# Rescheduling of the expert-gate computation, layer-norm and gate transpose across the steps of the feed-forward phase

A Trainium2 kernel in raw Bass, reviewed for correctness before it was run.

## The reference

~~~python
import numpy as np
import jax
import jax.numpy as jnp
def _softmax(x, axis=-1):
    return jax.nn.softmax(x, axis=axis)
def _gelu(x):
    return jax.nn.gelu(x, approximate=True)
def _silu(x):
    return jax.nn.silu(x)
def _sigmoid(x):
    return jax.nn.sigmoid(x)
def _layernorm(x, axis=-1, eps=1e-05):
    m = jnp.mean(x, axis=axis, keepdims=True)
    v = jnp.var(x, axis=axis, keepdims=True)
    return (x - m) / jnp.sqrt(v + eps)
def _scatter_add(tgt, idx, src, axis=0):
    return tgt.at[idx].add(src)
def _segment_sum(src, seg, n):
    return jax.ops.segment_sum(src, seg, n)
kernel_name = 'mk_macaron_d1_jaxref_r8_edc369'
def setup_inputs(seed: int=0):
    np.random.seed(seed)
    _w = jnp.asarray
    def _L0_attn_setup():
        import jax, jax.numpy as jnp
        import numpy as np
        D_MODEL = 128
        NUM_HEADS = 16
        B, S = (1, 512)
        key = jax.random.key(seed)
        kx, kq, kk, kv, ko = jax.random.split(key, 5)
        std = (1.0 / D_MODEL) ** 0.5
        def trunc(k):
            return std * jax.random.truncated_normal(k, -3.0, 3.0, (D_MODEL, D_MODEL), dtype=jnp.float32)
        return {'x': jax.random.normal(kx, (B, S, D_MODEL), dtype=jnp.float32), 'W_Q': trunc(kq), 'W_K': trunc(kk), 'W_V': trunc(kv), 'W_O': trunc(ko)}
    _L0_attn_in = _L0_attn_setup()
    def _L0_ffn_setup():
        import jax, jax.numpy as jnp
        import numpy as np
        NUM_EXPERTS = 8
        TOP_K = 2
        def _swiglu(x, w1, w2, w3):
            return jax.nn.silu(x @ w1) * (x @ w3) @ w2
        key = jax.random.key(seed)
        ks = jax.random.split(key, 9)
        B, S, D, H, E = (1, 128, 128, 128, NUM_EXPERTS)
        std = 0.02
        return {'x': jax.random.normal(ks[0], (B, S, D), jnp.float32), 'router_w': jax.random.normal(ks[1], (D, E), jnp.float32) * std, 'expert_bias': jnp.zeros((E,), jnp.float32), 'w1': jax.random.normal(ks[2], (E, D, H), jnp.float32) * std, 'w2': jax.random.normal(ks[3], (E, H, D), jnp.float32) * std, 'w3': jax.random.normal(ks[4], (E, D, H), jnp.float32) * std, 'sw1': jax.random.normal(ks[5], (D, H), jnp.float32) * std, 'sw2': jax.random.normal(ks[6], (H, D), jnp.float32) * std, 'sw3': jax.random.normal(ks[7], (D, H), jnp.float32) * std}
    _L0_ffn_in = _L0_ffn_setup()
    _d = {'L0_attn_x': _L0_attn_in['x'], 'L0_attn_W_Q': _L0_attn_in['W_Q'], 'L0_attn_W_K': _L0_attn_in['W_K'], 'L0_attn_W_V': _L0_attn_in['W_V'], 'L0_attn_W_O': _L0_attn_in['W_O'], 'L0_ffn_router_w': _L0_ffn_in['router_w'], 'L0_ffn_expert_bias': _L0_ffn_in['expert_bias'], 'L0_ffn_w1': _L0_ffn_in['w1'], 'L0_ffn_w2': _L0_ffn_in['w2'], 'L0_ffn_w3': _L0_ffn_in['w3'], 'L0_ffn_sw1': _L0_ffn_in['sw1'], 'L0_ffn_sw2': _L0_ffn_in['sw2'], 'L0_ffn_sw3': _L0_ffn_in['sw3']}
    _x0 = _d['L0_attn_x']
    _d['L0_attn_x'] = jax.random.normal(jax.random.fold_in(jax.random.key(seed), 1), (32, 256, 128), dtype=_x0.dtype)
    del _x0
    return _d
def reference(L0_attn_x, L0_attn_W_Q, L0_attn_W_K, L0_attn_W_V, L0_attn_W_O, L0_ffn_router_w, L0_ffn_expert_bias, L0_ffn_w1, L0_ffn_w2, L0_ffn_w3, L0_ffn_sw1, L0_ffn_sw2, L0_ffn_sw3):
    def _L0_attn_ref(x, W_Q, W_K, W_V, W_O):
        import jax, jax.numpy as jnp
        import numpy as np
        D_MODEL = 128
        NUM_HEADS = 16
        B, S = (1, 512)
        Bx, Sx, Dm = x.shape
        H = NUM_HEADS
        d_attn = Dm // H
        Q = x @ W_Q.T
        K = x @ W_K.T
        V = x @ W_V.T
        Q = Q.reshape(Bx, Sx, H, d_attn).transpose(0, 2, 1, 3)
        K = K.reshape(Bx, Sx, H, d_attn).transpose(0, 2, 1, 3)
        V = V.reshape(Bx, Sx, H, d_attn).transpose(0, 2, 1, 3)
        scale = 1.0 / jnp.sqrt(jnp.asarray(d_attn, dtype=x.dtype))
        attn = jnp.einsum('bhqd,bhkd->bhqk', Q, K) * scale
        causal = jnp.tril(jnp.ones((Sx, Sx), dtype=bool))
        attn = jnp.where(causal, attn, jnp.asarray(-jnp.inf, dtype=attn.dtype))
        probs = jax.nn.softmax(attn, axis=-1)
        y = jnp.einsum('bhqk,bhkd->bhqd', probs, V)
        y = y.transpose(0, 2, 1, 3).reshape(Bx, Sx, Dm)
        return y @ W_O.T
    def _L0_ffn_ref(x, router_w, expert_bias, w1, w2, w3, sw1, sw2, sw3):
        import jax, jax.numpy as jnp
        import numpy as np
        NUM_EXPERTS = 8
        TOP_K = 2
        def _swiglu(x, w1, w2, w3):
            return jax.nn.silu(x @ w1) * (x @ w3) @ w2
        B, S, D = x.shape
        E, K = (NUM_EXPERTS, TOP_K)
        N = B * S
        x_flat = x.reshape(N, D)
        logits = x_flat @ router_w
        scores = jax.nn.softmax(logits.astype(jnp.float32), axis=-1)
        _, sel = jax.lax.top_k(scores + expert_bias[None, :], K)
        top_scores = jnp.take_along_axis(scores, sel, axis=-1)
        flat_exp = sel.reshape(-1)
        order = jnp.argsort(flat_exp)
        exp_sorted = flat_exp[order]
        routed_input = x_flat[order // K]
        routed_output = jnp.zeros_like(routed_input)
        for e in range(E):
            mask = (exp_sorted == e)[:, None]
            y_e = _swiglu(routed_input, w1[e], w2[e], w3[e])
            routed_output = routed_output + jnp.where(mask, y_e, 0.0)
        unsorted = jnp.zeros((N * K, D), routed_output.dtype).at[order].set(routed_output)
        unsorted = unsorted.reshape(N, K, D)
        out_experts = jnp.einsum('nk,nkd->nd', top_scores, unsorted)
        shared_out = _swiglu(x_flat, sw1, sw2, sw3)
        return (shared_out + out_experts).reshape(B, S, D)
    x = L0_attn_x
    x = x + 0.5 * _L0_ffn_ref(_layernorm(x, axis=-1), L0_ffn_router_w, L0_ffn_expert_bias, L0_ffn_w1, L0_ffn_w2, L0_ffn_w3, L0_ffn_sw1, L0_ffn_sw2, L0_ffn_sw3)
    x = x + _L0_attn_ref(_layernorm(x, axis=-1), L0_attn_W_Q, L0_attn_W_K, L0_attn_W_V, L0_attn_W_O)
    x = x + 0.5 * _L0_ffn_ref(_layernorm(x, axis=-1), L0_ffn_router_w, L0_ffn_expert_bias, L0_ffn_w1, L0_ffn_w2, L0_ffn_w3, L0_ffn_sw1, L0_ffn_sw2, L0_ffn_sw3)
    return x
_drawn_inputs = setup_inputs
def setup_inputs(seed=0):
    import zlib
    import numpy as np
    out = dict(_drawn_inputs(seed))
    spreads = {'L0_ffn_expert_bias': (0.0, 0.8)}
    factors = {'L0_ffn_router_w': 8.0,
     'L0_ffn_w1': 8.0,
     'L0_ffn_w2': 8.0,
     'L0_ffn_w3': 8.0,
     'L0_ffn_sw1': 8.0,
     'L0_ffn_sw2': 8.0,
     'L0_ffn_sw3': 8.0}
    for name, (base, spread) in spreads.items():
        noise = np.random.default_rng([zlib.crc32(name.encode()), seed]).standard_normal(out[name].shape)
        drawn = base * np.exp(spread * noise) if base else spread * noise
        out[name] = jnp.asarray(drawn.astype(out[name].dtype))
    for name, factor in factors.items():
        out[name] = (out[name] * factor).astype(out[name].dtype)
    return out
~~~

## The kernel before

This version passed the check below.

Parts that the change does not touch are left out, as marked.

~~~python
from contextlib import ExitStack
import concourse.bass as bass
from concourse import mybir
ALU = mybir.AluOpType
ACT = mybir.ActivationFunctionType
AX = mybir.AxisListType
F32 = mybir.dt.float32
F16 = mybir.dt.float16
BF16 = mybir.dt.bfloat16
P = 128
SEQ = 256
TILES = 4
CHUNK = TILES * P
CHUNKS = 32 * SEQ // CHUNK
EXPERTS = 8
STEPS = EXPERTS + 1
LAG = 3
LN_EPS = 1e-5
HEADS = 16
HEAD = P // HEADS
GROUPS = 4
ROWS = P // GROUPS
MAX_ROW = 3 * HEAD
SCALE = float(HEAD) ** -0.5
UNITS = 4
FAR = 1e30
GATE_PARTS = (0, 2, 7, 12, 17, 20)
GATE_STEPS = GATE_PARTS[-1]
DMA = 16
def run_pairs(eng, chunk):
    chunk(0, 0)
    chunk(1, 1)
    with eng.Fori(1, CHUNKS // 2 - 1) as pair:
        chunk(pair * 2, 0)
        chunk(pair * 2 + 1, 1)
    chunk(CHUNKS - 2, 0)
    chunk(CHUNKS - 1, 1)
def is_first(c):
    return isinstance(c, int) and c == 0
def is_last(c):
    return isinstance(c, int) and c == CHUNKS - 1
def exists(c):
    return not isinstance(c, int) or 0 <= c < CHUNKS
def wait_count(eng, sem, value):
    if not isinstance(value, int) or value > 0:
        eng.wait_ge(sem, value)
LN_STEPS = 2 * TILES
def norm_stats(dve, nc, c, x, buf, step, scaled):
    base = c * LN_STEPS
    wait_count(dve, scaled, c)
    for t in range(TILES):
        nc.vector.bn_stats(buf["stats"][:, t, :], x[:, c * TILES + t, :]).then_inc(step, 1)
    dve.wait_ge(step, base + TILES)
    nc.vector.memset(buf["spare"][:, :], 0.0)
    for t in range(TILES):
        nc.vector.bn_aggr(buf["moments"][:, t, :], buf["stats"][:, t, :]).then_inc(step, 1)
def norm_root(pool, nc, c, buf, step, rooted):
    pool.wait_ge(step, (c + 1) * LN_STEPS)
    nc.gpsimd.tensor_tensor(buf["var_eps"][:, :], buf["moments"][:, :, 1], buf["eps"][:, :], ALU.add).then_inc(rooted, 1)
    pool.wait_ge(rooted, 2 * c + 1)
    nc.gpsimd.tensor_tensor(buf["rstd"][:, :], buf["var_eps"][:, :], buf["power"][:, :], ALU.pow).then_inc(rooted, 1)
def norm_scale(dve, nc, c, x, buf, rooted, scaled):
    dve.wait_ge(rooted, 2 * c + 2)
    for t in range(TILES):
        last = nc.vector.tensor_scalar(buf["xn"][:, t, :], x[:, c * TILES + t, :], buf["moments"][:, t, 0:1],
                                       buf["rstd"][:, t:t + 1], ALU.subtract, ALU.mult)
    last.then_inc(scaled, 1)
def ffn_phase(nc, x, consts, w, phase, x_dram, out):
    with ExitStack() as ctx:
        def sb(name, shape, dt):
            return ctx.enter_context(nc.sbuf_tensor(f"{name}_{phase}", shape, dt))
        def bank(name):
            return ctx.enter_context(nc.psum_tensor(f"{name}_{phase}", [P, CHUNK], F32))
        def sem(name):
            return ctx.enter_context(nc.semaphore(f"{name}_{phase}"))
# ... lines 76 to 90 left out
        yt = sb("yt", [P, CHUNK], F32)
        gate_t = [sb(f"gate_t{s}", [2 * EXPERTS, CHUNK], F16) for s in range(2)]
        g = {n: sb(n, [P, TILES, EXPERTS], F32) for n in
             ("shifted", "expd", "score", "biased", "hit", "rank", "first", "rest", "second", "gate")}
        top = {n: sb(n, [P, TILES], F32) for n in ("peak", "total", "inverse", "best1", "who1", "best2", "who2")}
        gate_parts = sb("gate_parts", [P, TILES, 2 * EXPERTS], F16)
        a_bank = [bank(f"a{s}") for s in range(2)]
        b_bank = [bank(f"b{s}") for s in range(2)]
        gate_bank, y_bank, t_bank, r_bank = bank("gate_b"), bank("y_b"), bank("t_b"), bank("r_b")
        logits = r_bank[:, 0:TILES * EXPERTS].rearrange("p (t e) -> p t e", e=EXPERTS)
        gate_tp = r_bank[0:2 * EXPERTS, 256:512].bitcast(F16)
        ln_rooted = sem("ln_rooted")
        x_loaded = [sem(f"x_loaded{s}") for s in range(2)]
        ln_step, ln_done, xt_done, xhi_done, xlo_done = (
            sem(n) for n in ("ln_step", "ln_done", "xt_done", "xhi_done", "xlo_done"))
        logits_done, gate_step, expd_done, gates_done, gate_tp_done, gate_t_done = (
            sem(n) for n in ("logits_done", "gate_step", "expd_done", "gates_done", "gate_tp_done", "gate_t_done"))
        a_done, b_done, silu_done, prod_done, gate_b_done, h_done = (
            sem(n) for n in ("a_done", "b_done", "silu_done", "prod_done", "gate_b_done", "h_done"))
        hhi_done, hlo_done, w2_done, yt_done, y_tok_done, x_added, stored = (
            sem(n) for n in ("hhi_done", "hlo_done", "w2_done", "yt_done", "y_tok_done", "x_added", "stored"))
        block = ctx.enter_context(nc.Block())
        @block.sync
        def _(sp):
            if x_dram is not None:
                src = x_dram.rearrange("(c p) d -> p c d", p=P)
                for c in range(CHUNKS):
                    wait_count(sp, x_loaded[c % 2], c // 2 * DMA)
                    sp.dma_start(x[:, c * TILES:(c + 1) * TILES, :],
                                 src[:, c * TILES:(c + 1) * TILES, :]).then_inc(x_loaded[c % 2], DMA)
            if out is not None:
                dst = out.rearrange("(c p) d -> p c d", p=P)
                with sp.Fori(0, CHUNKS) as c:
# ... lines 124 to 128 left out
        def _(dve):
            def norm(c, slot):
                if x_dram is not None:
                    dve.wait_ge(x_loaded[slot], ((c - slot) // 2 + 1) * DMA if isinstance(c, int)
                                else (c - slot) * (DMA // 2) + DMA)
                norm_stats(dve, nc, c, x, buf, ln_step, ln_done)
            def scale(c):
                wait_count(dve, xt_done, c)
                norm_scale(dve, nc, c, x, buf, ln_rooted, ln_done)
            def split_x(c, slot):
                dve.wait_ge(xhi_done, c + 1)
                nc.vector.tensor_tensor(xt_lo[slot][:, :], t_bank[:, :], xt_hi[slot][:, :],
                                        ALU.subtract).then_inc(xlo_done, 1)
            def gates(c, part):
                first, last = GATE_PARTS[part], GATE_PARTS[part + 1]
                if part > 0:
                    dve.wait_ge(gate_step, c * GATE_STEPS + first)
                done = [first]
                def then(ins):
                    done[0] += 1
                    ins.then_inc(gate_step, 1)
                    if done[0] < last:
                        dve.wait_ge(gate_step, c * GATE_STEPS + done[0])
                def wide(v):
                    return v[:, :].unsqueeze(2).to_broadcast([P, TILES, EXPERTS])
                bias = consts["bias"][:, :].unsqueeze(1).to_broadcast([P, TILES, EXPERTS])
                order = consts["order"][:, :].unsqueeze(1).to_broadcast([P, TILES, EXPERTS])
                if part == 0:
                    dve.wait_ge(logits_done, c + 1)
                    then(nc.vector.tensor_reduce(top["peak"][:, :], logits, AX.X, ALU.max))
                    then(nc.vector.tensor_tensor(g["shifted"][:, :, :], logits, wide(top["peak"]), ALU.subtract))
                if part == 1:
                    dve.wait_ge(expd_done, c + 1)
                    then(nc.vector.tensor_reduce(top["total"][:, :], g["expd"][:, :, :], AX.X, ALU.add))
                    then(nc.vector.reciprocal(top["inverse"][:, :], top["total"][:, :]))
                    then(nc.vector.tensor_tensor(g["score"][:, :, :], g["expd"][:, :, :], wide(top["inverse"]),
                                                 ALU.mult))
                    then(nc.vector.tensor_tensor(g["biased"][:, :, :], g["score"][:, :, :], bias, ALU.add))
                    then(nc.vector.tensor_reduce(top["best1"][:, :], g["biased"][:, :, :], AX.X, ALU.max))
                if part == 2:
                    then(nc.vector.tensor_tensor(g["hit"][:, :, :], g["biased"][:, :, :], wide(top["best1"]),
                                                 ALU.is_equal))
                    then(nc.vector.tensor_tensor(g["rank"][:, :, :], g["hit"][:, :, :], order, ALU.mult))
                    then(nc.vector.tensor_reduce(top["who1"][:, :], g["rank"][:, :, :], AX.X, ALU.max))
                    then(nc.vector.tensor_tensor(g["first"][:, :, :], g["rank"][:, :, :], wide(top["who1"]),
                                                 ALU.is_equal))
                    then(nc.vector.scalar_tensor_tensor(g["rest"][:, :, :], g["first"][:, :, :], -FAR,
                                                        g["biased"][:, :, :], ALU.mult, ALU.add))
                if part == 3:
                    then(nc.vector.tensor_reduce(top["best2"][:, :], g["rest"][:, :, :], AX.X, ALU.max))
                    then(nc.vector.tensor_tensor(g["hit"][:, :, :], g["rest"][:, :, :], wide(top["best2"]),
                                                 ALU.is_equal))
                    then(nc.vector.tensor_tensor(g["rank"][:, :, :], g["hit"][:, :, :], order, ALU.mult))
                    then(nc.vector.tensor_reduce(top["who2"][:, :], g["rank"][:, :, :], AX.X, ALU.max))
                    then(nc.vector.tensor_tensor(g["second"][:, :, :], g["rank"][:, :, :], wide(top["who2"]),
                                                 ALU.is_equal))
                if part == 4:
                    then(nc.vector.tensor_tensor(g["hit"][:, :, :], g["first"][:, :, :], g["second"][:, :, :],
                                                 ALU.add))
                    then(nc.vector.tensor_tensor(g["gate"][:, :, :], g["hit"][:, :, :], g["score"][:, :, :],
                                                 ALU.mult))
                    wait_count(dve, gate_tp_done, c)
                    then(nc.vector.tensor_copy(gate_parts[:, :, 0:EXPERTS], g["gate"][:, :, :]))
                    dve.wait_ge(gate_step, c * GATE_STEPS + done[0])
                    nc.vector.tensor_tensor(gate_parts[:, :, EXPERTS:2 * EXPERTS], g["gate"][:, :, :],
                                            gate_parts[:, :, 0:EXPERTS], ALU.subtract).then_inc(gates_done, 1)
                assert done[0] == last
            def swiglu(c, slot, e):
                n, k = c * STEPS + e, (slot + e) % 2
                dve.wait_ge(silu_done, n + 1)
                dve.wait_ge(b_done, n + 1)
                wait_count(dve, hhi_done, n - 2)
                wait_count(dve, hlo_done, n - 2)
                if e == 0:
                    nc.vector.tensor_tensor(h[e % 3][:, :], silu[k][:, :], b_bank[k][:, :], ALU.mult).then_inc(prod_done, 1)
                    return
                gated = c * EXPERTS + e - 1
                wait_count(dve, h_done, gated)
                nc.vector.tensor_tensor(prod[:, :], silu[k][:, :], b_bank[k][:, :], ALU.mult).then_inc(prod_done, 1)
                dve.wait_ge(prod_done, n + 1)
                dve.wait_ge(gate_b_done, gated + 1)
                nc.vector.tensor_tensor(h[e % 3][:, :], prod[:, :], gate_bank[:, :], ALU.mult).then_inc(h_done, 1)
            def residual(c):
                dve.wait_ge(y_tok_done, c + 1)
                nc.vector.tensor_tensor(x[:, bass.ds(c * TILES, TILES), :], x[:, bass.ds(c * TILES, TILES), :],
                                        t_bank[:, :].rearrange("p (t d) -> p t d", d=P), ALU.add).then_inc(x_added, 1)
            def chunk(c, slot):
                for e in range(STEPS):
                    swiglu(c, slot, e)
                    if e == 0 and not is_last(c):
                        split_x(c + 1, 1 - slot)
                    if e in (2, 3, 4, 5, 6) and not is_last(c):
                        gates(c + 1, e - 2)
                    if e == 5 and not is_first(c):
                        residual(c - 1)
                    if e == 6 and exists(c + 2):
                        norm(c + 2, slot)
                    if e == 7 and exists(c + 2):
                        scale(c + 2)
            norm(0, 0)
            scale(0)
            split_x(0, 0)
            norm(1, 1)
            scale(1)
            for part in range(len(GATE_PARTS) - 1):
                gates(0, part)
            run_pairs(dve, chunk)
            residual(CHUNKS - 1)
        @block.tensor
        def _(pe):
            def turn_x(c):
                pe.wait_ge(ln_done, c + 1)
                wait_count(pe, x_added, c - 2)
                for t in range(TILES):
                    last = nc.tensor.transpose(t_bank[:, t * P:(t + 1) * P], xn[:, t, :], ident[:, :])
                last.then_inc(xt_done, 1)
            def router(c, slot):
                pe.wait_ge(xhi_done, c + 1)
                pe.wait_ge(xlo_done, c + 1)
                wait_count(pe, gate_t_done, c)
                for t in range(TILES):
                    tile = slice(t * P, (t + 1) * P)
                    pairs = ((xt_hi, w["router_hi"]), (xt_hi, w["router_lo"]), (xt_lo, w["router_hi"]))
                    for i, (xs, ws) in enumerate(pairs):
                        last = nc.tensor.matmul(logits[:, t, :], xs[slot][:, tile], ws[:, :],
                                                start=(i == 0), stop=(i == 2))
                last.then_inc(logits_done, 1)
            def turn_gates(c):
                pe.wait_ge(gates_done, c + 1)
                for t in range(TILES):
                    last = nc.tensor.transpose(gate_tp[:, t * P:(t + 1) * P], gate_parts[:, t, :],
                                               consts["ident16"][:, :])
                last.then_inc(gate_tp_done, 1)
            def up(c, slot, e):
                n, k = c * STEPS + e, (slot + e) % 2
                if e == 0:
                    pe.wait_ge(xhi_done, c + 1)
                    pe.wait_ge(xlo_done, c + 1)
                for dst, name, free, done in ((a_bank, "w1", silu_done, a_done), (b_bank, "w3", prod_done, b_done)):
                    wait_count(pe, free, n - 1)
                    pairs = ((w[name + "_hi"], xt_hi), (w[name + "_lo"], xt_hi), (w[name + "_hi"], xt_lo))
                    for i, (ws, xs) in enumerate(pairs):
                        last = nc.tensor.matmul(dst[k][:, :], ws[:, e, :], xs[slot][:, :], start=(i == 0), stop=(i == 2))
                    last.then_inc(done, 1)
            def spread_gate(c, slot, e):
                if e == 1:
                    pe.wait_ge(gate_t_done, c + 1)
                wait_count(pe, h_done, c * EXPERTS + e - 1)
                nc.tensor.matmul(gate_bank[:, :], select_gate[:, e - 1, :], gate_t[slot][:, :],
                                 start=True, stop=True).then_inc(gate_b_done, 1)
            def down(c, slot, e):
# ... lines 280 to 285 left out
                for i, (ws, hs) in enumerate(pairs):
                    last = nc.tensor.matmul(y_bank[:, :], ws[:, e, :], hs[k][:, :],
                                            start=(e == 0 and i == 0), stop=(e == STEPS - 1 and i == 2))
                last.then_inc(w2_done, 1)
            def turn_y(c):
                pe.wait_ge(yt_done, c + 1)
                pe.wait_ge(xlo_done, min(c + 2, CHUNKS) if isinstance(c, int) else c + 2)
                for t in range(TILES):
                    last = nc.tensor.transpose(t_bank[:, t * P:(t + 1) * P], yt[:, t * P:(t + 1) * P], ident[:, :])
                last.then_inc(y_tok_done, 1)
            def chunk(c, slot):
                for e in range(STEPS):
                    up(c, slot, e)
                    if e > 0:
                        spread_gate(c, slot, e)
                    if e == 0 and not is_last(c):
                        turn_x(c + 1)
                    if e >= LAG:
                        down(c, slot, e - LAG)
                    elif not is_first(c):
                        down(c - 1, 1 - slot, STEPS - LAG + e)
                    if e == 1 and not is_last(c):
                        router(c + 1, 1 - slot)
                    if e == 4 and not is_first(c):
                        turn_y(c - 1)
                    if e == 7 and not is_last(c):
                        turn_gates(c + 1)
            turn_x(0)
            router(0, 0)
            turn_gates(0)
            run_pairs(pe, chunk)
            for e in range(STEPS - LAG, STEPS):
                down(CHUNKS - 1, 1, e)
            turn_y(CHUNKS - 1)
        @block.scalar
        def _(act):
            def split_x(c, slot):
                act.wait_ge(xt_done, c + 1)
                wait_count(act, b_done, (c - 1) * STEPS)
                nc.scalar.activation(xt_hi[slot][:, :], t_bank[:, :], ACT.Copy).then_inc(xhi_done, 1)
            def expd(c):
                act.wait_ge(gate_step, c * GATE_STEPS + GATE_PARTS[1])
                nc.scalar.activation(g["expd"][:, :, :], g["shifted"][:, :, :], ACT.Exp).then_inc(expd_done, 1)
            def take_gates(c, slot):
                act.wait_ge(gate_tp_done, c + 1)
                wait_count(act, gate_b_done, (c - 1) * EXPERTS)
                nc.scalar.activation(gate_t[slot][:, :], gate_tp, ACT.Copy).then_inc(gate_t_done, 1)
            def silu_a(c, slot, e):
                n, k = c * STEPS + e, (slot + e) % 2
                act.wait_ge(a_done, n + 1)
                wait_count(act, prod_done, n - 1)
                nc.scalar.activation(silu[k][:, :], a_bank[k][:, :], ACT.Silu).then_inc(silu_done, 1)
            def split_h(c, slot, e):
                n, k = c * STEPS + e, e % 3
                if e == 0:
                    act.wait_ge(prod_done, n + 1)
                else:
                    act.wait_ge(h_done, c * EXPERTS + e)
                wait_count(act, w2_done, n - 2)
                wait_count(act, hlo_done, n - 2)
                nc.scalar.activation(h_hi[k][:, :], h[k][:, :], ACT.Copy).then_inc(hhi_done, 1)
            def take_y(c):
                act.wait_ge(w2_done, (c + 1) * STEPS)
                wait_count(act, y_tok_done, c)
                nc.scalar.activation(yt[:, :], y_bank[:, :], ACT.Copy, scale=0.5).then_inc(yt_done, 1)
            def chunk(c, slot):
                for e in range(STEPS):
                    silu_a(c, slot, e)
                    if e == 0 and not is_last(c):
                        split_x(c + 1, 1 - slot)
                    if e > 0:
                        split_h(c, slot, e - 1)
                    elif not is_first(c):
                        split_h(c - 1, 1 - slot, STEPS - 1)
                    if e == 3 and not is_first(c):
                        take_y(c - 1)
                    if e == 3 and not is_last(c):
                        expd(c + 1)
                    if e == 8 and not is_last(c):
                        take_gates(c + 1, 1 - slot)
            split_x(0, 0)
            expd(0)
            take_gates(0, 0)
            run_pairs(act, chunk)
            split_h(CHUNKS - 1, 1, STEPS - 1)
            take_y(CHUNKS - 1)
        @block.gpsimd
        def _(pool):
            def low_part(c, e):
                n, k = c * STEPS + e, e % 3
                pool.wait_ge(hhi_done, n + 1)
                wait_count(pool, w2_done, n - 2)
                nc.gpsimd.tensor_tensor(h_lo[k][:, :], h[k][:, :], h_hi[k][:, :], ALU.subtract).then_inc(hlo_done, 1)
            def chunk(c, slot):
                for e in range(STEPS):
                    low_part(c, e)
                    if e == 5 and exists(c + 2):
                        norm_root(pool, nc, c + 2, buf, ln_step, ln_rooted)
            norm_root(pool, nc, 0, buf, ln_step, ln_rooted)
            norm_root(pool, nc, 1, buf, ln_step, ln_rooted)
            run_pairs(pool, chunk)
def split_weights(nc, consts, w, ffn, attn, bias, router):
    with ExitStack() as ctx:
        def sb(name, shape, dt):
            return ctx.enter_context(nc.sbuf_tensor(name, shape, dt))
        def sem(name):
            return ctx.enter_context(nc.semaphore(name))
        raw = {n: sb(f"raw_{n}", [P, STEPS, P], F32) for n in ("w1", "w3", "w2")}
        raw_router = sb("raw_router", [P, EXPERTS], F32)
        raw_attn = {n: sb(f"raw_{n}", [P, P], F32) for n in attn}
        turned_bank = ctx.enter_context(nc.psum_tensor("turned_bank", [P, 4 * P], F32))
        zeros = sb("zeros", [P, P], F32)
        loaded, zeroed, ident_done = sem("w_loaded"), sem("zeroed"), sem("ident_done")
        hi_done, lo_done, turned, tables = sem("w_hi_done"), sem("w_lo_done"), sem("w_turned"), sem("tables")
        loads = 6 + 2 + len(attn)
        names = ("w1", "w3", "w2")
        block = ctx.enter_context(nc.Block())
        @block.sync
        def _(sp):
# ... lines 405 to 408 left out
            sp.dma_start(raw_router[:, :], router).then_inc(loaded, DMA)
            sp.dma_start(consts["bias"][:, :], bias.rearrange("(a e) -> a e", a=1).to_broadcast([P, EXPERTS])
                         ).then_inc(loaded, DMA)
            for n in attn:
# ... lines 413 to 415 left out
        def _(pool):
            nc.gpsimd.memset(zeros[:, :], 0.0).then_inc(zeroed, 1)
            pool.wait_ge(zeroed, 1)
            nc.gpsimd.affine_select(out=consts["ident"][:, :], in_=zeros[:, :], compare_op=ALU.not_equal, fill=1.0,
                                    base=0, pattern=[[-1, P]], channel_multiplier=1).then_inc(ident_done, 1)
            nc.gpsimd.affine_select(out=consts["causal"][:, :], in_=zeros[:, :], compare_op=ALU.is_ge, fill=-FAR,
                                    base=0, pattern=[[-1, P]], channel_multiplier=1).then_inc(tables, 1)
            nc.gpsimd.memset(consts["eps"][:, :], LN_EPS).then_inc(tables, 1)
            nc.gpsimd.memset(consts["power"][:, :], -0.5).then_inc(tables, 1)
            for e in range(EXPERTS):
                nc.gpsimd.memset(consts["order"][:, e:e + 1], float(EXPERTS - e)).then_inc(tables, 1)
        @block.tensor
        def _(pe):
# ... lines 429 to 433 left out
        @block.scalar
        def _(act):
            act.wait_ge(loaded, loads * DMA)
            for n in names:
                nc.scalar.activation(w[n + "_hi"][:, :, :], raw[n][:, :, :], ACT.Copy).then_inc(hi_done, 1)
            nc.scalar.activation(w["router_hi"][:, :], raw_router[:, :], ACT.Copy).then_inc(hi_done, 1)
            act.wait_ge(turned, 1)
            nc.scalar.activation(w["attn_hi"][:, :, :], turned_bank[:, :].rearrange("p (i n) -> p i n", n=P),
                                 ACT.Copy).then_inc(hi_done, 1)
        @block.vector
        def _(dve):
# ... lines 445 to 448 left out
            K = 2 * EXPERTS
            nc.vector.tensor_tensor(consts["select_gate"][:, :, :],
                                    ident[0:K, 0:EXPERTS].unsqueeze(2).to_broadcast([K, EXPERTS, P]),
                                    ident[0:K, EXPERTS:K].unsqueeze(2).to_broadcast([K, EXPERTS, P]),
                                    ALU.add).then_inc(tables, 1)
            for i, n in enumerate(names):
                dve.wait_ge(hi_done, i + 1)
                nc.vector.tensor_tensor(w[n + "_lo"][:, :, :], raw[n][:, :, :], w[n + "_hi"][:, :, :],
                                        ALU.subtract).then_inc(lo_done, 1)
            dve.wait_ge(hi_done, 4)
            nc.vector.tensor_tensor(w["router_lo"][:, :], raw_router[:, :], w["router_hi"][:, :],
                                    ALU.subtract).then_inc(lo_done, 1)
            dve.wait_ge(hi_done, 5)
            nc.vector.tensor_tensor(w["attn_lo"][:, :, :], turned_bank[:, :].rearrange("p (i n) -> p i n", n=P),
                                    w["attn_hi"][:, :, :], ALU.subtract).then_inc(lo_done, 1)
            select_heads(nc, consts, tables)
def select_heads(nc, consts, tables):
    ident = consts["ident"][:, :].rearrange("p (g j d) -> p g j d", g=GROUPS, j=UNITS)
    for name, places in (("sel_q_hi", (0, 1)), ("sel_q_lo", (2,)), ("sel_k_hi", (0, 2)), ("sel_k_lo", (1,))):
        table = consts[name][:, :, :].rearrange("p g (j r) -> p g j r", r=ROWS)
        for place in range(ROWS // HEAD):
            dst = table[:, :, :, place * HEAD:(place + 1) * HEAD]
            if place in places:
                nc.vector.tensor_copy(dst, ident).then_inc(tables, 1)
            else:
                nc.vector.tensor_scalar(dst, ident, 0.0, None, ALU.mult).then_inc(tables, 1)
    nc.vector.tensor_reduce(consts["max_row"][:, :], consts["ident"][:, MAX_ROW:P:ROWS], AX.X,
                            ALU.add).then_inc(tables, 1)
PLACES = (((), ("q",), ("k",)), (("o10",), ("o11",), ("Q00",)), (("K00",), ("Q01",), ("K01",)),
          (("m10", "m11"), ("y1",), ()),
          (("z1",), ("Q10",), ("K10",)), (("o00",), ("o01",), ("Q11",)), (("K11",), ("v",), ("y0",)),
          (("m00", "m01"), ("x",), ("z0",)))
JOBS = [name for unit in PLACES for place in unit for name in place]
SHIFT = {n: -2 if n == "x" else -1 if n in ("m00", "m01") or n[0] in "qkQKv" else 1 if n in ("o10", "o11", "y1", "z1")
         else 0 for n in JOBS}
def jobs_of(turn):
    return [n for n in JOBS if exists(turn - SHIFT[n])]
def job_at(c, name):
    if isinstance(c, int):
        turn = c + SHIFT[name]
        n = sum(len(jobs_of(t)) for t in range(-2, turn)) + jobs_of(turn).index(name)
        return n % 2, n // 2
    n = sum(len(jobs_of(t)) for t in range(-2, 1)) + (SHIFT[name] - 1) * len(JOBS) + JOBS.index(name)
    return n % 2, c * (len(JOBS) // 2) + n // 2
def attention_phase(nc, x, consts, w):
    with ExitStack() as ctx:
        def sb(name, shape, dt):
            return ctx.enter_context(nc.sbuf_tensor(f"{name}_at", shape, dt))
        def bank(name):
            return ctx.enter_context(nc.psum_tensor(f"{name}_at", [P, CHUNK], F32))
        def sem(name):
            return ctx.enter_context(nc.semaphore(f"{name}_at"))
# ... lines 501 to 508 left out
        xt_hi, xt_lo = sb("xt_hi", [P, CHUNK], F16), sb("xt_lo", [P, CHUNK], F16)
        part = {n: sb(n, [P, CHUNK], F16) for n in ("q_hi", "q_lo", "k_hi", "k_lo")}
        q_pack = [sb(f"q_pack{s}", [P, GROUPS, CHUNK], F16) for s in range(2)]
        k_pack = [sb(f"k_pack{s}", [P, GROUPS, CHUNK], F16) for s in range(2)]
# ... lines 513 to 553 left out
        def _(pe):
# ... lines 555 to 563 left out
            def job(c, slot, name):
# ... lines 565 to 614 left out
                elif kind == "m":
# ... lines 616 to 618 left out
                    for g in range(GROUPS):
                        last = nc.tensor.matmul(dst[:, g * P:(g + 1) * P],
                                                neg_max[b][:, t, g, :, :].rearrange("p j r -> p (j r)"), ident16[:, :],
                                                start=True, stop=True)
                last.then_inc(done, 1)
            def scores(c, slot, b, j, parts=(0, 1, 2)):
                if j == 0 and parts[0] == 0:
# ... lines 626 to 704 left out
        def _(dve):
            def norm(c):
                norm_stats(dve, nc, c, x, buf, ln_step, ln_done)
            def scale(c):
                if not is_first(c):
                    wait_taken(dve, c - 1, "x")
                norm_scale(dve, nc, c, x, buf, ln_rooted, ln_done)
            def job(c, slot, name):
# ... lines 713 to 719 left out
                elif kind in "qk":
                    dve.wait_ge(qkhi_done, c * 2 + (1 if kind == "q" else 2))
                    last = nc.vector.tensor_tensor(part[kind + "_lo"][:, :], src[:, :], part[kind + "_hi"][:, :],
                                                   ALU.subtract)
# ... lines 724 to 731 left out
                elif kind == "o":
                    b, t = int(name[1]), int(name[2])
                    o = src[:, :].rearrange("p (j g r) -> p j g r", j=UNITS, r=ROWS)
                    nc.vector.reciprocal(inv[:, t, :, :], o[:, :, :, HEAD]).then_inc(inv_done, 1)
                    dve.wait_ge(inv_done, c * 4 + 2 * b + t + 1)
                    last = nc.vector.tensor_tensor(y[:, t, :].rearrange("p (g j d) -> p j g d", j=UNITS, d=HEAD),
# ... lines 738 to 743 left out
                elif kind == "z":
                    rows = x[:, bass.ds(c * TILES + 2 * int(name[1]), 2), :]
                    last = nc.vector.tensor_tensor(rows, rows, src[:, 0:SEQ].rearrange("p (t d) -> p t d", d=P),
                                                   ALU.add)
                last.then_inc(done, 1)
            def maxima(c, b, j, parts=(0, 1, 2)):
                for i in parts:
# ... lines 751 to 753 left out
                    dst = (neg_max[b][:, 0, :, j, MAX_ROW] if i == 0 else neg_max[b][:, 1, 2 * i - 2:2 * i, j, MAX_ROW])
                    nc.vector.tensor_reduce(dst, src, AX.X, ALU.max, negate=True).then_inc(max_done, 1)
            def turn(c, slot):
                for b in range(2):
# ... lines 758 to 790 left out
        @block.scalar
        def _(act):
            def job(c, slot, name):
                kind = name[0]
                if kind in "Qmoz":
                    return
                if kind == "y":
                    b = int(name[1])
                    if b == 1:
                        wait_taken(act, c, "z0")
                    elif not is_first(c):
                        wait_taken(act, c - 1, "z1")
                src, done = take(act, c, name)
                if kind == "x":
                    nc.scalar.activation(xt_hi[:, :], src[:, :], ACT.Copy).then_inc(xhi_done, 1)
                elif kind in "qk":
                    nc.scalar.activation(part[kind + "_hi"][:, :], src[:, :], ACT.Copy).then_inc(qkhi_done, 1)
                elif kind == "K":
                    nc.scalar.activation(packed(k_pack[slot], name), src[:, :].rearrange("p (g n) -> p g n", n=SEQ),
                                         ACT.Identity, bias=consts["max_row"][:, :]).then_inc(done, 1)
                elif kind == "v":
                    nc.scalar.activation(v_ones[slot][:, :, :, 0:HEAD],
                                         src[:, :].rearrange("p (t h d) -> p t h d", t=TILES, d=HEAD),
                                         ACT.Copy).then_inc(done, 1)
                elif kind == "y":
                    nc.scalar.activation(yt_hi[:, :], src[:, 0:SEQ], ACT.Copy).then_inc(yhi_done, 1)
            def exponents(c, b, j):
                unit = c * 2 * UNITS + b * UNITS + j
                for i in range(3):
                    act.wait_ge(st_done, unit * 3 + i + 1)
                    if i == 0:
                        wait_count(act, pv_done, unit - 1)
                    nc.scalar.activation(probs[j % 2][:, i, :], prob_bank[i][:, :], ACT.Exp,
                                         scale=SCALE).then_inc(exp_done, 1)
            def take_o(c, b, j):
                unit = c * 2 * UNITS + b * UNITS + j
                act.wait_ge(pv_done, unit + 1)
                nc.scalar.activation(o_t[b][:, j, :], o_bank[:, 0:SEQ], ACT.Copy).then_inc(o_done, 1)
            def turn(c, slot):
                for b in range(2):
                    for j in range(UNITS):
# ... lines 832 to 841 left out
                        turn_jobs(job, c, slot, places[2])
            act.wait_ge(buffers_set, 1)
            turn_jobs(job, -2, 0, ("x",))
            turn_jobs(job, -1, 1, JOBS)
# ... lines 846 to 868 left out
def macaron_kernel(nc, L0_attn_x, L0_attn_W_Q, L0_attn_W_K, L0_attn_W_V, L0_attn_W_O, L0_ffn_router_w,
                   L0_ffn_expert_bias, L0_ffn_w1, L0_ffn_w2, L0_ffn_w3, L0_ffn_sw1, L0_ffn_sw2, L0_ffn_sw3, out):
    with ExitStack() as ctx:
        def sb(name, shape, dt):
            return ctx.enter_context(nc.sbuf_tensor(name, shape, dt))
# ... lines 874 to 897 left out
_INS = ['L0_attn_x', 'L0_attn_W_Q', 'L0_attn_W_K', 'L0_attn_W_V', 'L0_attn_W_O', 'L0_ffn_router_w',
        'L0_ffn_expert_bias', 'L0_ffn_w1', 'L0_ffn_w2', 'L0_ffn_w3', 'L0_ffn_sw1', 'L0_ffn_sw2', 'L0_ffn_sw3']
_OUTS = [((32, 256, 128), 'float32')]
def kernel(**inputs):
# ... lines 902 to 907 left out
    for name in _INS:
        a = _np.ascontiguousarray(inputs[name])
        arrays[f"in_{name}_dram"] = a
        args.append(nc.dram_tensor(f"in_{name}_dram", a.shape, _mybir.dt.from_np(a.dtype), kind="ExternalInput").ap())
    for i, (shape, dtype) in enumerate(_OUTS):
        dt = _mybir.dt.from_np(_np.dtype(dtype))
        args.append(nc.dram_tensor(f"out_{i}_dram", shape, dt, kind="ExternalOutput").ap())
# ... lines 915 to 919 left out
~~~

## The change

The change spreads the 21 Vector instructions that compute the next chunk's gates thinly over the expert steps, two at a time. One group runs between the two multiplies of `swiglu` and one after it, following the table `GATE_PLACES`. Layer-norm for chunk c+2 moves earlier, and the gate transpose and its evacuation move to step 0 of the chunk that uses them. On PE, `spread_gate` is issued after `down`, and on ScalarE `take_y` comes before `silu_a`, so that waits are filled with ready work. `gates_done` is folded into `gate_step`, which now counts 21 per chunk.

~~~diff
--- before.py
+++ after.py
@@ -23,10 +23,10 @@
 MAX_ROW = 3 * HEAD
 SCALE = float(HEAD) ** -0.5
 UNITS = 4
 FAR = 1e30
-GATE_PARTS = (0, 2, 7, 12, 17, 20)
-GATE_STEPS = GATE_PARTS[-1]
+GATE_PLACES = (0, 0, 0, 0, 0, 1, 2, 2, 2, 4, 6, 8, 10, 12, 14, 16, 18, 20, 21)
+GATE_STEPS = GATE_PLACES[-1]
 DMA = 16
 def run_pairs(eng, chunk):
     chunk(0, 0)
     chunk(1, 1)
@@ -102,10 +102,10 @@
         ln_rooted = sem("ln_rooted")
         x_loaded = [sem(f"x_loaded{s}") for s in range(2)]
         ln_step, ln_done, xt_done, xhi_done, xlo_done = (
             sem(n) for n in ("ln_step", "ln_done", "xt_done", "xhi_done", "xlo_done"))
-        logits_done, gate_step, expd_done, gates_done, gate_tp_done, gate_t_done = (
-            sem(n) for n in ("logits_done", "gate_step", "expd_done", "gates_done", "gate_tp_done", "gate_t_done"))
+        logits_done, gate_step, expd_done, gate_tp_done, gate_t_done = (
+            sem(n) for n in ("logits_done", "gate_step", "expd_done", "gate_tp_done", "gate_t_done"))
         a_done, b_done, silu_done, prod_done, gate_b_done, h_done = (
             sem(n) for n in ("a_done", "b_done", "silu_done", "prod_done", "gate_b_done", "h_done"))
         hhi_done, hlo_done, w2_done, yt_done, y_tok_done, x_added, stored = (
             sem(n) for n in ("hhi_done", "hlo_done", "w2_done", "yt_done", "y_tok_done", "x_added", "stored"))
@@ -138,62 +138,77 @@
             def split_x(c, slot):
                 dve.wait_ge(xhi_done, c + 1)
                 nc.vector.tensor_tensor(xt_lo[slot][:, :], t_bank[:, :], xt_hi[slot][:, :],
                                         ALU.subtract).then_inc(xlo_done, 1)
-            def gates(c, part):
-                first, last = GATE_PARTS[part], GATE_PARTS[part + 1]
-                if part > 0:
-                    dve.wait_ge(gate_step, c * GATE_STEPS + first)
-                done = [first]
-                def then(ins):
-                    done[0] += 1
-                    ins.then_inc(gate_step, 1)
-                    if done[0] < last:
-                        dve.wait_ge(gate_step, c * GATE_STEPS + done[0])
+            def gates(c, first, last):
                 def wide(v):
                     return v[:, :].unsqueeze(2).to_broadcast([P, TILES, EXPERTS])
                 bias = consts["bias"][:, :].unsqueeze(1).to_broadcast([P, TILES, EXPERTS])
                 order = consts["order"][:, :].unsqueeze(1).to_broadcast([P, TILES, EXPERTS])
-                if part == 0:
-                    dve.wait_ge(logits_done, c + 1)
-                    then(nc.vector.tensor_reduce(top["peak"][:, :], logits, AX.X, ALU.max))
-                    then(nc.vector.tensor_tensor(g["shifted"][:, :, :], logits, wide(top["peak"]), ALU.subtract))
-                if part == 1:
-                    dve.wait_ge(expd_done, c + 1)
-                    then(nc.vector.tensor_reduce(top["total"][:, :], g["expd"][:, :, :], AX.X, ALU.add))
-                    then(nc.vector.reciprocal(top["inverse"][:, :], top["total"][:, :]))
-                    then(nc.vector.tensor_tensor(g["score"][:, :, :], g["expd"][:, :, :], wide(top["inverse"]),
-                                                 ALU.mult))
-                    then(nc.vector.tensor_tensor(g["biased"][:, :, :], g["score"][:, :, :], bias, ALU.add))
-                    then(nc.vector.tensor_reduce(top["best1"][:, :], g["biased"][:, :, :], AX.X, ALU.max))
-                if part == 2:
-                    then(nc.vector.tensor_tensor(g["hit"][:, :, :], g["biased"][:, :, :], wide(top["best1"]),
-                                                 ALU.is_equal))
-                    then(nc.vector.tensor_tensor(g["rank"][:, :, :], g["hit"][:, :, :], order, ALU.mult))
-                    then(nc.vector.tensor_reduce(top["who1"][:, :], g["rank"][:, :, :], AX.X, ALU.max))
-                    then(nc.vector.tensor_tensor(g["first"][:, :, :], g["rank"][:, :, :], wide(top["who1"]),
-                                                 ALU.is_equal))
-                    then(nc.vector.scalar_tensor_tensor(g["rest"][:, :, :], g["first"][:, :, :], -FAR,
-                                                        g["biased"][:, :, :], ALU.mult, ALU.add))
-                if part == 3:
-                    then(nc.vector.tensor_reduce(top["best2"][:, :], g["rest"][:, :, :], AX.X, ALU.max))
-                    then(nc.vector.tensor_tensor(g["hit"][:, :, :], g["rest"][:, :, :], wide(top["best2"]),
-                                                 ALU.is_equal))
-                    then(nc.vector.tensor_tensor(g["rank"][:, :, :], g["hit"][:, :, :], order, ALU.mult))
-                    then(nc.vector.tensor_reduce(top["who2"][:, :], g["rank"][:, :, :], AX.X, ALU.max))
-                    then(nc.vector.tensor_tensor(g["second"][:, :, :], g["rank"][:, :, :], wide(top["who2"]),
-                                                 ALU.is_equal))
-                if part == 4:
-                    then(nc.vector.tensor_tensor(g["hit"][:, :, :], g["first"][:, :, :], g["second"][:, :, :],
-                                                 ALU.add))
-                    then(nc.vector.tensor_tensor(g["gate"][:, :, :], g["hit"][:, :, :], g["score"][:, :, :],
-                                                 ALU.mult))
-                    wait_count(dve, gate_tp_done, c)
-                    then(nc.vector.tensor_copy(gate_parts[:, :, 0:EXPERTS], g["gate"][:, :, :]))
-                    dve.wait_ge(gate_step, c * GATE_STEPS + done[0])
-                    nc.vector.tensor_tensor(gate_parts[:, :, EXPERTS:2 * EXPERTS], g["gate"][:, :, :],
-                                            gate_parts[:, :, 0:EXPERTS], ALU.subtract).then_inc(gates_done, 1)
-                assert done[0] == last
+                for step in range(first, last):
+                    if step == 0:
+                        dve.wait_ge(logits_done, c + 1)
+                    elif step == 2:
+                        dve.wait_ge(expd_done, c + 1)
+                    else:
+                        dve.wait_ge(gate_step, c * GATE_STEPS + step)
+                    if step == 0:
+                        done = nc.vector.tensor_reduce(top["peak"][:, :], logits, AX.X, ALU.max)
+                    elif step == 1:
+                        done = nc.vector.tensor_tensor(g["shifted"][:, :, :], logits, wide(top["peak"]), ALU.subtract)
+                    elif step == 2:
+                        done = nc.vector.tensor_reduce(top["total"][:, :], g["expd"][:, :, :], AX.X, ALU.add)
+                    elif step == 3:
+                        done = nc.vector.reciprocal(top["inverse"][:, :], top["total"][:, :])
+                    elif step == 4:
+                        done = nc.vector.tensor_tensor(g["score"][:, :, :], g["expd"][:, :, :], wide(top["inverse"]),
+                                                       ALU.mult)
+                    elif step == 5:
+                        done = nc.vector.tensor_tensor(g["biased"][:, :, :], g["score"][:, :, :], bias, ALU.add)
+                    elif step == 6:
+                        done = nc.vector.tensor_reduce(top["best1"][:, :], g["biased"][:, :, :], AX.X, ALU.max)
+                    elif step == 7:
+                        done = nc.vector.tensor_tensor(g["hit"][:, :, :], g["biased"][:, :, :], wide(top["best1"]),
+                                                       ALU.is_equal)
+                    elif step == 8:
+                        done = nc.vector.tensor_tensor(g["rank"][:, :, :], g["hit"][:, :, :], order, ALU.mult)
+                    elif step == 9:
+                        done = nc.vector.tensor_reduce(top["who1"][:, :], g["rank"][:, :, :], AX.X, ALU.max)
+                    elif step == 10:
+                        done = nc.vector.tensor_tensor(g["first"][:, :, :], g["rank"][:, :, :], wide(top["who1"]),
+                                                       ALU.is_equal)
+                    elif step == 11:
+                        done = nc.vector.scalar_tensor_tensor(g["rest"][:, :, :], g["first"][:, :, :], -FAR,
+                                                              g["biased"][:, :, :], ALU.mult, ALU.add)
+                    elif step == 12:
+                        done = nc.vector.tensor_reduce(top["best2"][:, :], g["rest"][:, :, :], AX.X, ALU.max)
+                    elif step == 13:
+                        done = nc.vector.tensor_tensor(g["hit"][:, :, :], g["rest"][:, :, :], wide(top["best2"]),
+                                                       ALU.is_equal)
+                    elif step == 14:
+                        done = nc.vector.tensor_tensor(g["rank"][:, :, :], g["hit"][:, :, :], order, ALU.mult)
+                    elif step == 15:
+                        done = nc.vector.tensor_reduce(top["who2"][:, :], g["rank"][:, :, :], AX.X, ALU.max)
+                    elif step == 16:
+                        done = nc.vector.tensor_tensor(g["second"][:, :, :], g["rank"][:, :, :], wide(top["who2"]),
+                                                       ALU.is_equal)
+                    elif step == 17:
+                        done = nc.vector.tensor_tensor(g["hit"][:, :, :], g["first"][:, :, :], g["second"][:, :, :],
+                                                       ALU.add)
+                    elif step == 18:
+                        done = nc.vector.tensor_tensor(g["gate"][:, :, :], g["hit"][:, :, :], g["score"][:, :, :],
+                                                       ALU.mult)
+                    elif step == 19:
+                        wait_count(dve, gate_tp_done, c)
+                        done = nc.vector.tensor_copy(gate_parts[:, :, 0:EXPERTS], g["gate"][:, :, :])
+                    else:
+                        done = nc.vector.tensor_tensor(gate_parts[:, :, EXPERTS:2 * EXPERTS], g["gate"][:, :, :],
+                                                       gate_parts[:, :, 0:EXPERTS], ALU.subtract)
+                    done.then_inc(gate_step, 1)
+            def beside(c, e, place):
+                first, last = GATE_PLACES[2 * e + place], GATE_PLACES[2 * e + place + 1]
+                if not is_last(c):
+                    gates(c + 1, first, last)
             def swiglu(c, slot, e):
                 n, k = c * STEPS + e, (slot + e) % 2
                 dve.wait_ge(silu_done, n + 1)
                 dve.wait_ge(b_done, n + 1)
@@ -204,8 +219,9 @@
                     return
                 gated = c * EXPERTS + e - 1
                 wait_count(dve, h_done, gated)
                 nc.vector.tensor_tensor(prod[:, :], silu[k][:, :], b_bank[k][:, :], ALU.mult).then_inc(prod_done, 1)
+                beside(c, e, 0)
                 dve.wait_ge(prod_done, n + 1)
                 dve.wait_ge(gate_b_done, gated + 1)
                 nc.vector.tensor_tensor(h[e % 3][:, :], prod[:, :], gate_bank[:, :], ALU.mult).then_inc(h_done, 1)
             def residual(c):
@@ -216,23 +232,21 @@
                 for e in range(STEPS):
                     swiglu(c, slot, e)
                     if e == 0 and not is_last(c):
                         split_x(c + 1, 1 - slot)
-                    if e in (2, 3, 4, 5, 6) and not is_last(c):
-                        gates(c + 1, e - 2)
+                    if e == 1 and exists(c + 2):
+                        norm(c + 2, slot)
+                    if e == 3 and exists(c + 2):
+                        scale(c + 2)
                     if e == 5 and not is_first(c):
                         residual(c - 1)
-                    if e == 6 and exists(c + 2):
-                        norm(c + 2, slot)
-                    if e == 7 and exists(c + 2):
-                        scale(c + 2)
+                    beside(c, e, 1)
             norm(0, 0)
             scale(0)
             split_x(0, 0)
             norm(1, 1)
             scale(1)
-            for part in range(len(GATE_PARTS) - 1):
-                gates(0, part)
+            gates(0, 0, GATE_STEPS)
             run_pairs(dve, chunk)
             residual(CHUNKS - 1)
         @block.tensor
         def _(pe):
@@ -253,9 +267,9 @@
                         last = nc.tensor.matmul(logits[:, t, :], xs[slot][:, tile], ws[:, :],
                                                 start=(i == 0), stop=(i == 2))
                 last.then_inc(logits_done, 1)
             def turn_gates(c):
-                pe.wait_ge(gates_done, c + 1)
+                pe.wait_ge(gate_step, (c + 1) * GATE_STEPS)
                 for t in range(TILES):
                     last = nc.tensor.transpose(gate_tp[:, t * P:(t + 1) * P], gate_parts[:, t, :],
                                                consts["ident16"][:, :])
                 last.then_inc(gate_tp_done, 1)
@@ -295,25 +309,24 @@
                 last.then_inc(y_tok_done, 1)
             def chunk(c, slot):
                 for e in range(STEPS):
                     up(c, slot, e)
-                    if e > 0:
-                        spread_gate(c, slot, e)
                     if e == 0 and not is_last(c):
                         turn_x(c + 1)
                     if e >= LAG:
                         down(c, slot, e - LAG)
                     elif not is_first(c):
                         down(c - 1, 1 - slot, STEPS - LAG + e)
+                    if e == 0:
+                        turn_gates(c)
+                    else:
+                        spread_gate(c, slot, e)
                     if e == 1 and not is_last(c):
                         router(c + 1, 1 - slot)
                     if e == 4 and not is_first(c):
                         turn_y(c - 1)
-                    if e == 7 and not is_last(c):
-                        turn_gates(c + 1)
             turn_x(0)
             router(0, 0)
-            turn_gates(0)
             run_pairs(pe, chunk)
             for e in range(STEPS - LAG, STEPS):
                 down(CHUNKS - 1, 1, e)
             turn_y(CHUNKS - 1)
@@ -323,9 +336,9 @@
                 act.wait_ge(xt_done, c + 1)
                 wait_count(act, b_done, (c - 1) * STEPS)
                 nc.scalar.activation(xt_hi[slot][:, :], t_bank[:, :], ACT.Copy).then_inc(xhi_done, 1)
             def expd(c):
-                act.wait_ge(gate_step, c * GATE_STEPS + GATE_PARTS[1])
+                act.wait_ge(gate_step, c * GATE_STEPS + 2)
                 nc.scalar.activation(g["expd"][:, :, :], g["shifted"][:, :, :], ACT.Exp).then_inc(expd_done, 1)
             def take_gates(c, slot):
                 act.wait_ge(gate_tp_done, c + 1)
                 wait_count(act, gate_b_done, (c - 1) * EXPERTS)
@@ -349,24 +362,23 @@
                 wait_count(act, y_tok_done, c)
                 nc.scalar.activation(yt[:, :], y_bank[:, :], ACT.Copy, scale=0.5).then_inc(yt_done, 1)
             def chunk(c, slot):
                 for e in range(STEPS):
+                    if e == 3 and not is_first(c):
+                        take_y(c - 1)
                     silu_a(c, slot, e)
                     if e == 0 and not is_last(c):
                         split_x(c + 1, 1 - slot)
                     if e > 0:
                         split_h(c, slot, e - 1)
                     elif not is_first(c):
                         split_h(c - 1, 1 - slot, STEPS - 1)
-                    if e == 3 and not is_first(c):
-                        take_y(c - 1)
+                    if e == 0:
+                        take_gates(c, slot)
                     if e == 3 and not is_last(c):
                         expd(c + 1)
-                    if e == 8 and not is_last(c):
-                        take_gates(c + 1, 1 - slot)
             split_x(0, 0)
             expd(0)
-            take_gates(0, 0)
             run_pairs(act, chunk)
             split_h(CHUNKS - 1, 1, STEPS - 1)
             take_y(CHUNKS - 1)
         @block.gpsimd
@@ -378,9 +390,9 @@
                 nc.gpsimd.tensor_tensor(h_lo[k][:, :], h[k][:, :], h_hi[k][:, :], ALU.subtract).then_inc(hlo_done, 1)
             def chunk(c, slot):
                 for e in range(STEPS):
                     low_part(c, e)
-                    if e == 5 and exists(c + 2):
+                    if e == 1 and exists(c + 2):
                         norm_root(pool, nc, c + 2, buf, ln_step, ln_rooted)
             norm_root(pool, nc, 0, buf, ln_step, ln_rooted)
             norm_root(pool, nc, 1, buf, ln_step, ln_rooted)
             run_pairs(pool, chunk)
~~~

## The check

The check is the build for the chip, then a run in the instruction-level simulator with its race detector on. The run must end, and the outputs must be finite and agree with the reference within bounds. The ways it can end:

A. it passes
B. a data race: two accesses to the same memory (SBUF, PSUM or DRAM) that nothing orders, a PSUM bank conflict among them
C. a semaphore race: a wait that different increments can meet, or an increment or clear that is not ordered with a wait and can change what the wait sees
D. deadlock or hang: instructions wait on each other for ever, whether the build finds the cycle, the simulator stops, or the run times out
E. NaN or inf turns up in an output or on the way
F. wrong values: finite, but they differ from the reference by more than the check allows
G. a read of memory that was never written or still holds another tile's data, or an access out of bounds
H. the build refuses the kernel: no space, an operand or instruction that the hardware rules do not allow, or a check of the builder such as low-precision accumulation
I. the chip stops the program with an error

## The review, before the run

**Table.** `GATE_PLACES` has 19 entries, and `2 * e + place + 1` reaches at most 18. Place 0 of e=0 is never called because `swiglu` returns early, but that range is 0..0. The rest gives e=2: 0 | 1; e=4: 2,3 | 4,5; e=5: 6,7 | 8,9; e=6: 10,11 | 12,13; e=7: 14,15 | 16,17; e=8: 18,19 | 20. Every step runs once, in order, and the prologue runs `gates(0, 0, GATE_STEPS)`.

**gate_step.** Each chunk adds 21, all from Vector.
- Steps other than 0 and 2 wait for `c * GATE_STEPS + step`, so every result is complete before it is read.
- Step 2 waits on `expd_done`, and `expd` itself waits for `c * 21 + 2`.
- Step 0 waits on `logits_done`. `router(c+1)` waits on `gate_t_done >= c+1`, which follows `turn_gates(c)`, which follows `gate_step >= (c+1)*21`. No count can run ahead into the next chunk, and reuse of `peak`, `hit`, `rank` and `gate` is covered.

**r_bank (least trusted).** It holds both logits and `gate_tp`. The order is `turn_gates(c)` at PE e=0, then `take_gates(c)` on ScalarE, then `router(c+1)` at e=1 behind `gate_t_done`. Steps 0 and 1 follow, then `turn_gates(c+1)` behind `(c+2)*21`. No two engines meet in the bank. Router accumulation groups close before any transpose, and each opens with `start`.

**gate_parts and gate_t.** Step 19 of chunk c+1 waits for `gate_tp_done >= c+1`, which `turn_gates(c)` supplies at e=0 of chunk c. `gate_t[slot]` is overwritten only after `gate_b_done >= (c-1)*8`, that is, after all `spread_gate` calls of chunk c-2.

**Deadlock, PE.** At e=0, `turn_gates(c)` needs Vector to finish step 8 of chunk c-1. That needs `spread_gate(c-1,8)`, which PE has already issued. `spread_gate(c,e)` now follows `down(c,e-3)`, which needs `h_lo` of e-3. That depends on `spread_gate(c,e-3)`, three steps earlier. `down(c-1,8)` at e=2 needs `split_h(c-1,8)`, which ScalarE runs at e=0 before `take_gates(c)`.

**Deadlock, step 0 inside swiglu(c,2).** It blocks the second multiply until `router(c+1)`, issued at PE e=1. That router needs `split_x(c+1)` (Vector e=0) and `take_gates(c)` (ScalarE e=0), and nothing from `h(c,2)`.

**Deadlock, steps 2 and 3 inside swiglu(c,4).** They wait on `expd(c+1)` at ScalarE e=3. That needs step 1 at the end of Vector e=2, plus `take_y(c-1)`, `silu_a(c,3)` and `split_h(c,2)`. None of these needs Vector e=4.

**take_y earlier.** It waits for `w2_done >= 9c`, which is `down(c-1,8)` at PE e=2, and for `y_tok_done >= c-1`. `down(c,0)` comes at PE e=3. The guard of `y_bank` lies in unshown, unchanged lines, and the earlier order already relied on it.

**Norm.** `norm(c+2)` at e=1 waits `ln_done >= c+2`, from `scale(c+1)` at e=3 of the previous chunk. Pool's `norm_root(c+2)` follows `low_part(c,1)`, which needs `split_h(c,1)` at ScalarE e=2. Vector waits for the root only at e=3, and `swiglu(c,3)` needs only `low_part(c,0)`. `scale` waits `xt_done >= c+2`, from `turn_x(c+1)` at PE e=0, so `xn` is not overwritten early.

**t_bank.** `turn_x(c+1)` waits `x_added >= c-1`, reached at e=5 of chunk c-1. `turn_y(c-1)` follows the router, which waited `xlo_done >= c+2`.

**Ends.** `beside` is skipped on the last chunk, while `turn_gates` and `take_gates` run for all 16. The last wait is 16*21 = 336, which is met. `norm` and `norm_root` share the guard `exists(c + 2)`.

**Numerics and shapes.** The gate arithmetic, operands and dtypes are unchanged.

Chances: A 89%, B 3%, C 1%, D 4%, E 0.5%, F 1%, G 0.5%, H 0.5%, I 0.5%.

Forecast: A

## The result

The version passed the check.

## Why

The run ended with no race, hang or wrong value reported. No variant with a part left out was run, so the slips below are read from the code and marked not run.

**The gate table.** `GATE_PLACES` runs gate steps 0 to 20 once each, in order, over expert steps 2, 4, 5, 6, 7 and 8. Steps other than 0 and 2 wait for `c * GATE_STEPS + step`, so each result is complete before it is read. Step 2 waits on `expd_done`, and `expd` itself waits for `c * GATE_STEPS + 2`. That count also orders the two tiles shared with ScalarE. `expd` cannot be overwritten before the previous chunk's steps 2 and 4 have read it. `shifted` is rewritten only after the previous step 2 saw `expd_done`.

**The shared bank.** `r_bank` holds both `logits` and `gate_tp`. On PE, `turn_gates(c)` stands at e=0 and `router(c+1)` at e=1. Between them ScalarE runs `take_gates(c)`, and the router waits on `gate_t_done`. The next transpose waits on `pe.wait_ge(gate_step, (c + 1) * GATE_STEPS)`, which comes after Vector's last read of `logits`. Had `turn_gates(c)` been placed after the router on PE, PE would stop before reaching it, first at `spread_gate(c,1)`, waiting for a `take_gates(c)` that needs that transpose: a deadlock (not run).

**Waits inside swiglu.** Vector in `swiglu(c,4)` stops at gate step 2 until ScalarE has run `expd(c+1)`. ScalarE reaches that at e=3, after `take_y(c-1)`, `silu_a(c,3)` and `split_h(c,2)`. These and `expd` itself need Vector only as far as `h(c,2)` and gate step 1, both issued at e=2. If gate steps 0 to 2 had all been put in place 0 of e=2, they would stand before the second multiply of `swiglu(c,2)`. `split_h(c,2)`, ahead of `expd` on ScalarE, needs that multiply, so the two engines would wait for each other (not run).

**Layer norm.** On Vector `norm(c+2)` is at e=1 and `scale(c+2)` at e=3. On Pool `norm_root` follows `low_part(c,1)`, whose `h` input Vector has produced before it stops in `scale`, and whose `h_hi` input comes from `split_h(c,1)` at ScalarE e=2. If Pool had kept `e == 5`, the root would stand behind `low_part(c,5)`. Vector, stopped in `scale` at e=3, would never produce `h(c,5)`: a deadlock (not run). `xn` is safe because `scale` waits on `xt_done`.

**Both ends.** `turn_gates(c)` and `take_gates(c)` lost their `is_last` guard and their prologue call together, so all 16 chunks get both. With the guard kept, the last chunk's `spread_gate` would wait for a `gate_t_done` of 16 that never comes (not run). The gate production of chunk c+1 keeps its guard inside `beside`.

**Slots.** `gate_t[slot]` is rewritten only after `gate_b_done` reaches `(c - 1) * EXPERTS`, when all gate spreads of chunk c-2 are done. `gate_parts` is rewritten at gate step 19 after `gate_tp_done`.

**Not settled.** The guard of `y_bank` against `down(c,0)` lies in lines left out, which the diff does not touch. Whether the new schedule is faster is not shown.

## On a chip

The simulator pass does not show that the new interleaving saves time on a chip, and no chip run is shown. For order, the code puts a semaphore wait before each dependent gate step; the Trainium skill's page "VectorE: DVE Perf Modes" reports stale reads on trn2 between dependent Vector instructions without one.

## The review in hindsight

The forecast of a pass was right. Two steps decided it. One was counting out the 18 ranges of `GATE_PLACES`. The other was placing each new blocking wait against the engine that releases it, as in "`split_h(c,2)`. None of these needs Vector e=4." The norm move was checked the same way, by asking which `low_part` stands in front of `norm_root`.

There are three small flaws, none of which changes the result. "needs Vector to finish step 8 of chunk c-1" means expert step 8, whose gate steps are 18 to 20; read as gate step 8 it would be wrong. The reuse check named `peak`, `hit`, `rank` and `gate` but not `expd` and `shifted`, the two gate tiles that pass between Vector and ScalarE. They are closed by the `gate_step` and `expd_done` waits. The `t_bank` line rests on the router of the same chunk, which the last chunk skips. There the `xlo_done` wait in `turn_y`, with its count of 16, covers it, as does the wait of the router in the chunk before.

## What to carry to other kernels

When work moves between steps of a software pipeline, write each engine's new instruction order. For every wait, check that the releasing instruction does not stand behind something that needs the waiter. When a producer or its consumer on another engine moves, recheck the place of the other: here `norm`, `norm_root` and `scale` all changed step. When a call moves from "prepare chunk c+1" to "prepare chunk c", check its prologue call and its last-chunk guard as a pair. Then recount every wait that shares its semaphore.
